# A change to a kernel

A Trainium2 kernel in raw Bass. Each change is traced through the code before it is run; then its result is given, and at the end why.

## The inputs

From the reference program:

~~~python
kernel_name = 'mk_seq_preln_d2_jaxref_r8_2044e9'
~~~

The reference program's inputs, by name, type and shape:

~~~text
L0_attn_hidden_states: float32 [8, 256, 128]
L0_attn_W_qkv: float32 [2048, 128]
L0_attn_conv_w: float32 [2048, 1, 4]
L0_attn_W_z: float32 [1024, 128]
L0_attn_W_b: float32 [16, 128]
L0_attn_W_a: float32 [16, 128]
L0_attn_dt_bias: float32 [16]
L0_attn_A_log: float32 [16]
L0_attn_norm_weight: float32 [64]
L0_attn_W_out: float32 [128, 1024]
L0_ffn_gate_w: float32 [8, 128]
L0_ffn_gate_b: float32 [8]
L0_ffn_w1: float32 [8, 128, 176]
L0_ffn_b1: float32 [8, 176]
L0_ffn_w3: float32 [8, 128, 176]
L0_ffn_b3: float32 [8, 176]
L0_ffn_w2: float32 [8, 176, 128]
L0_ffn_b2: float32 [8, 128]
L0_ffn_sw1: float32 [128, 176]
L0_ffn_sb1: float32 [176]
L0_ffn_sw3: float32 [128, 176]
L0_ffn_sb3: float32 [176]
L0_ffn_sw2: float32 [176, 128]
L0_ffn_sb2: float32 [128]
L1_attn_ln1_g: float32 [128]
L1_attn_ln1_b: float32 [128]
L1_attn_ln2_g: float32 [128]
L1_attn_ln2_b: float32 [128]
L1_attn_Wqkv: float32 [128, 384]
L1_attn_Wo: float32 [128, 128]
L1_attn_W1: float32 [128, 512]
L1_attn_b1: float32 [512]
L1_attn_W2: float32 [512, 128]
L1_attn_b2: float32 [128]
L1_ffn_shared_up: float32 [1, 128, 512]
L1_ffn_shared_down: float32 [1, 512, 128]
L1_ffn_routed_up: float32 [8, 128, 512]
L1_ffn_routed_down: float32 [8, 512, 128]
L1_ffn_router_w: float32 [128, 8]
~~~

## The kernel

This version passes the check below. Parts that the changes do not touch are left out, as marked.

~~~python
from contextlib import ExitStack
import numpy as np
import concourse.bass as bass
from concourse import mybir
F32 = mybir.dt.float32
BF16 = mybir.dt.bfloat16
ALU = mybir.AluOpType
ACT = mybir.ActivationFunctionType
X_AXIS = mybir.AxisListType.X
XY_AXIS = mybir.AxisListType.XY
P = 128
SEQS, SEQ = 8, 256
CH = SEQ // P
PAIRS, G = SEQS // 2, 2 * CH
KH, VH, DH = 8, 16, 64
QK_TILES, V_TILES = 4, 8
MIX = 2 * QK_TILES + V_TILES
NP = MIX // 2
TAPS = 4
BATCH = 4
NB = VH // BATCH
BLOCK = 32
QUADS = P // BLOCK
HEADS = CH * VH
# ... lines 25 to 28 left out
AH, AD, AP = 16, 8, 32
# ... lines 30 to 43 left out
S_UNITS = tuple((sq, c, g0, AG if c == 0 else AG // 2) for sq in range(2) for c, g0 in ((0, 0), (1, 0), (1, 2)))
T_UNITS = tuple((sq, kc, g0, AG // 2 if kc == 0 else AG) for sq in range(2) for kc, g0 in ((0, 0), (0, 2), (1, 0)))
# ... lines 46 to 53 stand in the diff
ARENA = 44032
AT_MIX, AT_REST = 11520, 13568
DVE_STEPS2 = 161
POOL_STEPS2 = 1
def constants():
# ... lines 59 to 67 left out
    for j in range(CH):
        for q, scale in enumerate((AD ** -0.5, 1.0)):
            at = (j * 2 + q) * AD
# ... lines 71 to 79 left out
    def did(self, instruction):
        self.n += 1
        instruction.then_inc(self.sem, 1)
# ... lines 83 to 85 left out
def program(nc, t, out):
    with ExitStack() as ctx:
# ... lines 88 to 92 left out
        ident, ident0 = con[:, C_ID:C_ID + P], con[:, C_ID0:C_ID0 + P]
# ... lines 94 to 116 left out
        x_in = sb("x_in", [P, CH, P])
        x_res = sb("x_res", [P, CH, P])
# ... lines 119 to 125 left out
        def carve(phase, shape, at=None):
            n = int(np.prod(shape))
            if at is None:
                at = taken[phase]
# ... lines 130 to 136 left out
        at = carve(1, [HEADS, P])
        atc = carve(1, [HEADS, BLOCK])
        inv = carve(1, [BLOCK, BLOCK])
        inv_tmp = carve(1, [256])
        tt = carve(1, [HEADS, 2 * BLOCK])
        xs32 = carve(1, [HEADS, BLOCK])
        xs64 = carve(1, [HEADS, DH])
        assert taken[1] == AT_MIX
        uc = atc
# ... lines 146 to 153 left out
        w_mix = carve(1, [MIX * P])
        w1 = carve(1, [UP0 * P], at=AT_MIX)
        assert taken[1] == AT_REST
        w_z = carve(1, [VH * DH])
        w_out = carve(1, [V_TILES, P])
        mix_qk = [carve(1, [2 * QK_TILES, SEQ]) for _ in range(2)]
        mix_v = carve(1, [V_TILES, SEQ])
        hz = carve(1, [CH, VH, DH])
        hT3 = carve(1, [3, SEQ])
# ... lines 163 to 189 left out
        hzT = w_eps[:, :, :].rearrange("p (m a) d -> p m (a d)", a=2)
# ... lines 191 to 226 left out
        ps = ctx.enter_context(nc.psum_tensor("ps", [P, 8, 512], F32))
# ... lines 228 to 247 left out
        def after(engine, name, count):
            if count > 0:
                engine.wait_ge(s[name], count)
# ... lines 251 to 262 left out
        def conv_tile(f, m):
            return mix_qk[f % 2][:, m, :] if m < 2 * QK_TILES else mix_v[:, m - 2 * QK_TILES, :]
# ... lines 265 to 267 left out
        def _(sp):
# ... lines 269 to 271 left out
            sp.dma_start(w_mix, t["w_mix"]).then_inc(s["w_a_in"], 16)
            sp.dma_start(w_z, t["w_z"]).then_inc(s["w_a_in"], 16)
            sp.dma_start(w_out[:, :, :], t["w_out"]).then_inc(s["w_a_in"], 16)
            sp.dma_start(x_in[:, :, :], tokens(t["x"], 0)).then_inc(s["x_loaded"], 16)
            for it in range(-2, SEQS):
                has_i, has_n, has_f = stages(it)
# ... lines 278 to 280 left out
                if has_i:
                    sp.wait_ge(s["x_updated"], CH * (it + 1))
                    sp.dma_start(tokens(out, it), x_res[:, :, :]).then_inc(s["x1_stored"], 16)
                    if it + 1 < SEQS:
                        sp.dma_start(x_in[:, :, :], tokens(t["x"], it + 1)).then_inc(s["x_loaded"], 16)
                if it + 2 == SEQS - 1:
                    sp.wait_ge(s["mix_psum"], NP * SEQS)
                    sp.dma_start(w1, t["w1"]).then_inc(s["w1_in"], 16)
                if it + 1 == SEQS - 1:
                    sp.wait_ge(s["b64_psum"], 4 * SEQS)
                    sp.wait_ge(s["um_blocks"], QUADS * SEQS)
# ... lines 292 to 299 left out
            sp.wait_ge(s["x1_stored"], 16 * SEQS)
# ... lines 301 to 310 left out
        def _(pool):
# ... lines 312 to 320 left out
            pool.dma_start(w2r[DH:DH + H1R, 1:E:2, :], t["w2r"][DH:DH + H1R, 0:E // 2, :]).then_inc(s["w_b_in"], 16)
# ... lines 322 to 331 left out
            pool.memset(tt[:, :, :], 0.0).then_inc(s["setup_pool"], 1)
# ... lines 333 to 356 left out
            for it in range(-2, SEQS):
                has_i, has_n, has_f = stages(it)
# ... lines 359 to 378 left out
            def pair_layers(it, more):
# ... lines 380 to 389 left out
                pool.tensor_tensor(x2[:, :, :], x2[:, :, :], h_tok[:, :, :], ALU.add).then_inc(s["h_pool"], 1)
# ... lines 391 to 401 left out
        def _(act):
# ... lines 403 to 417 left out
            def turned_norm(f):
                act.wait_ge(s["d_hT_psum"], f + 1)
                after(act, "z_psum", 4 * (f - 2))
                act.activation(hT3[:, f % 3, :], ps[:, 3, 0:SEQ], ACT.Copy).then_inc(s["d_hT_ready"], 1)
            def exponentials(f):
                act.wait_ge(s["exp_in_ready"], f + 1)
                after(act, "logdec_ready", f)
                act.activation(exp_out[:, :, :], exp_in[:, :, :], ACT.Exp).then_inc(s["exp_done"], 1)
            def decays(f):
                act.wait_ge(s["logdec_ready"], f + 1)
                after(act, "arow_psum", CH * NB * (f - 1))
                act.activation(decay[f % 2][:, :, :], log_decay[:, :, :], ACT.Exp).then_inc(s["decay_ready"], 1)
            def seed(f, p):
                act.wait_ge(s["mix_psum"], NP * f + p + 1)
                if p == 0:
                    after(act, "qs_psum", 2 * (f - 1))
                if p == QK_TILES:
# ... lines 435 to 441 stand in the diff
                if p < QK_TILES:
                    both = mix_qk[f % 2][:, 2 * p:2 * p + 2, :]
                else:
                    both = mix_v[:, 2 * p - 2 * QK_TILES:2 * p - 2 * QK_TILES + 2, :]
                act.activation(both, both, ACT.Silu).then_inc(s["qk_silu" if p < QK_TILES else "v_silu"], 1)
            def v_tokens(n, c, j):
                act.wait_ge(s["vtok_psum"], 4 * n + 2 * c + j + 1)
                after(act, "e_psum", 4 * n)
                act.activation(v_tok[:, c, 8 * j:8 * (j + 1), :], ps[:, 3 + j, :].rearrange("p (a b) -> p a b", b=DH),
                               ACT.Copy).then_inc(s["vtok_ready"], 1)
# ... lines 452 to 456 left out
            def diagonal_blocks(n, c):
                hs = slice(VH * c, VH * (c + 1))
                act.wait_ge(s["at_ready"], CH * NB * n + NB * (c + 1))
                after(act, "b32_psum", 2 * n)
                after(act, "um_blocks", QUADS * n)
                for q in range(QUADS):
                    r = slice(BLOCK * q, BLOCK * (q + 1))
                    act.activation(atc[r, hs, :], at[r, hs, r], ACT.Copy).then_inc(s["atc_ready"], 1)
# ... lines 465 to 471 stand in the diff
                act.activation(tt[BLOCK:2 * BLOCK, :, BLOCK:2 * BLOCK], tt[BLOCK:2 * BLOCK, :, 0:BLOCK], ACT.Copy)\
                    .then_inc(s["t2_ready"], 1)
            def unit_blocks(n, q):
                act.wait_ge(s["uc_ready"], n + 1)
                after(act, "e_psum", 4 * n)
                r = slice(BLOCK * q, BLOCK * (q + 1))
                act.activation(um[r, :, r], uc[r, :, :], ACT.Copy).then_inc(s["um_blocks"], 1)
            def merged32(n, c):
# ... lines 480 to 486 stand in the diff
                act.activation(um[0:32, hs, 32:64], src[0:32], ACT.Copy).then_inc(s["u32_ready"], 1)
            def solved64(n, c, g):
                hs = slice(VH * c + 8 * g, VH * c + 8 * (g + 1))
                act.wait_ge(s["a64_psum"], 4 * n + 2 * c + g + 1)
                after(act, "b64_psum", 4 * n)
                act.activation(xs64[64:128, hs, :], ps[64:128, LEVEL64[2 * c + g], :].rearrange("p (h d) -> p h d", d=DH), ACT.Copy)\
                    .then_inc(s["x64_ready"], 1)
            def merged64(n, c, g):
                hs = slice(VH * c + 8 * g, VH * c + 8 * (g + 1))
                act.wait_ge(s["b64_psum"], 4 * n + 2 * c + g + 1)
                act.activation(um[0:64, hs, 64:128], ps[0:64, MERGE64[2 * c + g], :].rearrange("p (h d) -> p h d", d=DH), ACT.Copy)\
                    .then_inc(s["u64_ready"], 1)
            def solutions(i, c):
                if c == 0:
                    after(act, "o_psum", 4 * i)
                else:
                    act.wait_ge(s["o_psum"], 4 * i + 2)
                    act.wait_ge(s["we_ready"], NB * (i + 1))
                for g in range(2):
                    act.wait_ge(s["e_psum"], 4 * i + 2 * c + g + 1)
                    act.activation(eps[:, 8 * g:8 * (g + 1), :], ps[:, 5 + g, :].rearrange("p (a b) -> p a b", b=DH), ACT.Copy)\
                        .then_inc(s["e_ready"], 1)
            def gate(i, c, j):
# ... lines 510 to 516 stand in the diff
                after(act, "qs_psum", 2 * i)
                act.activation(state[:, :, :], ps[:, 6, :].rearrange("p (a b) -> p a b", b=P), ACT.Copy)\
                    .then_inc(s["s_ready"], 1)
            def squares(i, c):
                act.wait_ge(s["hz_ready"], 4 * i + 2 * (c + 1))
                after(act, "o_var", CH * i + c)
                act.activation(hsq[:, :, :], hz[:, c, :, :], ACT.Square).then_inc(s["hz_sq"], 1)
            def turned_heads(i, c, j):
                act.wait_ge(s["hzT_psum"], 4 * i + 2 * c + j + 1)
                if c == 0:
# ... lines 527 to 533 stand in the diff
                i, n, f = it, it + 1, it + 2
                if has_i:
                    solutions(i, 0)
                    gate(i, 0, 0)
                    gate(i, 0, 1)
                if has_f:
                    turned_norm(f)
# ... lines 541 to 569 stand in the diff
                    solved32(n, 1)
# ... lines 571 to 608 stand in the diff
                act.wait_ge(s["hT_psum"], i * N_HT + 1)
                act.activation(hT0, ps[:, 7, :], ACT.Copy).then_inc(s["hT_ready"], 1)
            def pair_layers(it, more):
                def transpose_out(k, gb=None):
                    act.wait_ge(s["hT_psum"], it * N_HT + k + 1)
                    src = ps[:, 7, :]
                    if gb is None:
                        act.activation(hT, src, ACT.Copy).then_inc(s["hT_ready"], 1)
# ... lines 617 to 666 left out
                act.activation(a_outT, ps[:, 4, :], ACT.Copy).then_inc(s["aoT_ready"], 1)
# ... lines 668 to 686 left out
        def _(pe):
            pe.wait_ge(s["consts_in"], 16)
            pe.wait_ge(s["setup_pool"], 3)
            pe.wait_ge(s["setup_dve"], 2)
            pe.wait_ge(s["w_a_in"], 64)
            pe.wait_ge(s["norm_scaled"], 1)
            def turn_norm(i, f, has_i):
                pe.wait_ge(s["d_h_ready"], f + 1)
                if has_i:
                    pe.wait_ge(s["z_done"], 4 * i + 1)
                else:
                    after(pe, "conv_done", NP * f)
                for c in range(CH):
                    mm = pe.transpose(ps[:, 3, c * P:(c + 1) * P], h_tok[:, c, :], ident)
# ... lines 701 to 707 left out
            def turn_decay(n):
                pe.transpose(ps[0:VH, 4, P:2 * P], decay[n % 2][:, 1, :], ident).then_inc(s["decT_psum"], 1)
            def turn_gamma(n):
# ... lines 711 to 719 stand in the diff
                    pe.wait_ge(s["d_hT_ready"], f + 1)
# ... lines 721 to 749 stand in the diff
                    mm = pe.matmul(ps[:, k % 2, h * P:(h + 1) * P], decay[n % 2][:, c, v:v + 1].to_broadcast([P, P]), ident0,
                                   start=True, stop=True)
                mm.then_inc(s["arow_psum"], 1)
            def key_products(n, k):
                c, b = k // NB, k % NB
# ... lines 755 to 760 stand in the diff
                    m, r = khead(2 * b + g)
                    mm = pe.matmul(ps[:, 2, 2 * P * g:2 * P * (g + 1)].rearrange("p (q n) -> p q n", q=2),
                                   mix_qk[n % 2][r:r + DH, QK_TILES + m, cs], mix_qk[n % 2][r:r + DH, m::QK_TILES, cs],
                                   start=True, stop=True)
                mm.then_inc(s["kk_psum"], 1)
            def v_tokens(i, n, f, c, j, has_i):
                if c == 0 and j == 0:
                    pe.wait_ge(s["v_silu"], (NP - QK_TILES) * (n + 1))
                    if has_i:
                        pe.wait_ge(s["z_done"], 4 * (i + 1))
                    else:
                        pe.wait_ge(s["d_hT_ready"], f + 1)
                elif c == 0:
                    pe.wait_ge(s["gam_ready"], n + 1)
                else:
                    pe.wait_ge(s["vtok_ready"], 4 * n + j + 1)
                for m in range(4):
                    mm = pe.transpose(ps[:, 3 + j, m * P:(m + 1) * P], mix_v[:, 4 * j + m, c * P:(c + 1) * P], ident)
                mm.then_inc(s["vtok_psum"], 1)
            def k_tokens(n):
                pe.wait_ge(s["vtok_ready"], 4 * n + 3)
# ... lines 782 to 796 stand in the diff
                    pe.wait_ge(s["uc_ready"], n + 1)
                pe.wait_ge(s["x32_ready"], 2 * n + c + 1)
# ... lines 799 to 809 stand in the diff
                for h in range(8):
                    v = VH * c + 8 * g + h
                    mm = pe.matmul(ps[64:128, LEVEL64[2 * c + g], DH * h:DH * (h + 1)], at[0:64, v, 64:128], tt[0:64, v, :],
                                   start=True, stop=True)
                mm.then_inc(s["a64_psum"], 1)
            def merge64(n, c, g):
                if c == 0 and g == 0:
                    pe.wait_ge(s["um_blocks"], QUADS * n + 2)
                pe.wait_ge(s["x64_ready"], 4 * n + min(2 * c + g + 2, 4))
                if c == 1 and g == 1:
                    pe.wait_ge(s["u64_ready"], 4 * n + 1)
                for h in range(8):
                    v = VH * c + 8 * g + h
                    mm = pe.matmul(ps[0:64, MERGE64[2 * c + g], DH * h:DH * (h + 1)], xs64[64:128, v, :], um[64:128, v, 64:128],
                                   start=True, stop=True)
                mm.then_inc(s["b64_psum"], 1)
            def solve(i, c):
                for g in range(2):
# ... lines 828 to 837 stand in the diff
                        v = 8 * g + h
                        mm = pe.matmul(ps[:, 5 + g, h * DH:(h + 1) * DH], um[:, VH * c + v, :], v_tok[:, c, v, :],
                                       start=True, stop=True)
                    mm.then_inc(s["e_psum"], 1)
# ... lines 842 to 847 stand in the diff
                        v = 8 * g + h
                        mm = pe.matmul(ps[:, (7, 5)[g], h * DH:(h + 1) * DH], dm[i % 2][:, VH * c + v, :], eps[:, v, :],
                                       start=True, stop=True)
                    mm.then_inc(s["o_psum"], 1)
            def end_state(i):
                pe.wait_ge(s["ktok_ready"], i + 1)
                for k in range(KH):
                    m, r = khead(k)
                    if k % 2 == 0:
                        pe.wait_ge(s["we_ready"], NB * i + k // 2 + 1)
                    mm = pe.matmul(ps[r:r + DH, 6, m * P:(m + 1) * P], k_tok[:, m, r:r + DH],
                                   w_eps[:, 2 * k:2 * k + 2, :].rearrange("p a b -> p (a b)"), start=True, stop=True)
                mm.then_inc(s["s_psum"], 1)
            def from_state(i, first, banks, frees, done):
                for g in range(2):
                    pe.wait_ge(s[frees[g][0]], frees[g][1])
                    for m in range(QK_TILES):
                        r = DH * g
# ... lines 866 to 900 stand in the diff
                if has_n:
                    decay_rows(n, 2)
                    key_products(n, 1)
                if has_i:
                    gate(i, f, has_f, 0, 0)
# ... lines 906 to 930 stand in the diff
                    turn_gamma(n)
# ... lines 932 to 993 stand in the diff
                    mm = pe.transpose(ps[:, 7, c * P:(c + 1) * P], h_tok[:, c, :], ident)
                mm.then_inc(s["hT_psum"], 1)
            def pair_layers(it, more):
                def turn_tokens(k, src, ln):
# ... lines 998 to 1197 left out
        def _(dve):
            dve.wait_ge(s["consts_in"], 16)
            dve.tensor_copy(ident_bf[:, :], ident).then_inc(s["setup_dve"], 1)
# ... lines 1201 to 1209 left out
            def norm_before(me, src, chunks, prefix):
# ... lines 1211 to 1218 left out
                dve.tensor_scalar(var_eps[:, lo:hi], mv[:, lo:hi, 1], 1e-5, None, ALU.add).then_inc(s[prefix + "ln_var"], 1)
# ... lines 1220 to 1234 left out
            def convolve(me, f, p):
                dve.wait_ge(s["seeded"], f * MIX + 2 * p + 2)
                for sh in range(1, TAPS):
                    if sh > 1:
                        me.settle()
# ... lines 1240 to 1246 stand in the diff
                ins.then_inc(s["conv_done"], 1)
            def exponents(me, i):
                dve.wait_ge(s["ba_psum"], i + 1)
                after(dve, "exp_done", i)
# ... lines 1251 to 1254 left out
                dve.scalar_tensor_tensor(exp_in[:, :, VH:2 * VH], pre[:, :, :], -1.0, pre[:, :, :], ALU.mult, ALU.min)\
                    .then_inc(s["exp_in_ready"], 1)
            def log_decays(me, i, part):
# ... lines 1258 to 1292 left out
            def scan(me, n, k):
                heads = slice(BATCH * k, BATCH * (k + 1))
                dve.wait_ge(s["diag_ready"], CH * NB * n + k + 1)
                dve.wait_ge(s["arow_psum"], CH * NB * n + k + 1)
                d = dm[n % 2][:, heads, :].rearrange("p h n -> p (h n)")
                dve.tensor_tensor_scan(d, ps[:, k % 2, :], d, 0.0, ALU.mult, ALU.add).then_inc(s["scan_done"], 1)
                if k < NB:
                    if k == 0:
                        after(dve, "we_ready", NB * (n - 1))
                    dve.wait_ge(s["scan_done"], CH * NB * n + k + 1)
                    me.did(dve.tensor_copy(w_last[n % 2][:, heads], dm[n % 2][:, heads, P - 1]))
            def products(me, n, k):
                heads = slice(BATCH * k, BATCH * (k + 1))
                dve.wait_ge(s["kk_psum"], CH * NB * n + k + 1)
                dve.wait_ge(s["scan_done"], CH * NB * n + k + 1)
# ... lines 1308 to 1315 left out
                dve.tensor_tensor(d, qk[:, :, 0:1, :].to_broadcast([P, 2, 2, P]), d, ALU.mult).then_inc(s["pt_ready"], 1)
            def gamma(me, n):
                dve.wait_ge(s["decT_psum"], n + 1)
                after(dve, "gam_psum", n)
                me.did(dve.tensor_copy(decT[:, :], ps[0:VH, 4, P:2 * P]))
                me.settle()
                dve.tensor_tensor_scan(gamT[0:VH, :], decT[:, :], zerosT[:, :], 1.0, ALU.mult, ALU.add)\
                    .then_inc(s["gamT_ready"], 1)
# ... lines 1324 to 1333 stand in the diff
                    me.did(dve.tensor_tensor(tmp, inv[:, j + 1:BLOCK, j:j + 1].to_broadcast([P, rows, j]),
# ... lines 1335 to 1340 stand in the diff
                    .then_inc(s["tt_ready"], 1)
                dve.transpose(uc.rearrange("p b i -> p i b"), inv).then_inc(s["uc_ready"], 1)
            g16 = over_last(gam[:, :], DH)
            def halves(bank):
                return ps[:, bank, :].rearrange("p (h d) -> p h d", d=DH)
            def gated(me, i, c, g):
                hs = slice(8 * g, 8 * (g + 1))
                if g == 0:
                    dve.wait_ge(s["z_done"], 4 * i + 2 * (c + 1))
# ... lines 1350 to 1355 left out
                dve.scalar_tensor_tensor(hz[:, c, hs, :], o, -DH ** -0.5, hz[:, c, hs, :], ALU.mult, ALU.mult)\
                    .then_inc(s["hz_ready"], 1)
            def sum_squares(me, i, c):
                dve.wait_ge(s["hz_sq"], CH * i + c + 1)
                me.did(dve.tensor_reduce(ssq[:, :], hsq[:, :, :], X_AXIS, ALU.add))
                me.settle()
                dve.tensor_scalar(ssq[:, :], ssq[:, :], 1.0 / DH, 1e-6, ALU.mult, ALU.add).then_inc(s["o_var"], 1)
            def normalise(i, c):
                dve.wait_ge(s["o_rstd_ready"], CH * i + c + 1)
                dve.tensor_tensor(hz[:, c, :, :], hz[:, c, :, :], over_last(o_rstd[:, :], DH), ALU.mult)\
                    .then_inc(s["hn_ready"], 1)
            def residual(i, c):
                if c == 0:
# ... lines 1369 to 1375 stand in the diff
                    hs = slice(8 * g, 8 * (g + 1))
                    dve.wait_ge(s["ks_psum"], 2 * i + g + 1)
                    me.did(dve.tensor_tensor(kstate[:, hs, :], halves((7, 5)[g]), g16[:, hs, :], ALU.mult))
                    me.settle()
                    dve.tensor_tensor(v_tok[:, 1, hs, :], v_tok[:, 1, hs, :], kstate[:, hs, :], ALU.add)\
                        .then_inc(s["r_ready"], 1)
            def query_state(me, i):
                for g in range(2):
                    hs = slice(8 * g, 8 * (g + 1))
                    dve.wait_ge(s["qs_psum"], 2 * i + g + 1)
# ... lines 1386 to 1388 left out
            for it in range(-2, SEQS):
                has_i, has_n, has_f = stages(it)
# ... lines 1391 to 1407 left out
                if has_n:
                    scan(me, n, 4)
                    products(me, n, 3)
                if has_f:
                    exponents(me, f)
                if has_n:
# ... lines 1414 to 1448 stand in the diff
                    convolve(me, f, 1)
                if has_i:
                    normalise(i, 1)
                if has_f:
                    for p in range(2, NP - 1):
# ... lines 1454 to 1464 left out
            def pair_layers(it, more):
# ... lines 1466 to 1511 left out
                for k, i in enumerate(UP_ORDER):
# ... lines 1513 to 1515 left out
                    dve.scalar_tensor_tensor(prod[(k // 2) % 2][:, k % 2, :], ps[:, 2 * (k % 3), :], b1[:, i:i + 1],
                                             gate3[k % 4], ALU.add, ALU.mult).then_inc(s["prod_ready"], 1)
# ... lines 1518 to 1681 left out
~~~

## The check

Each version is built for the chip and then run in the instruction-level simulator with its race detector on. The run must end, and the outputs must be finite and agree with the reference within bounds. A version can fail by a data race, a semaphore race, a deadlock, NaN or inf, wrong values, a read of memory that it has not written, or a refusal by the build. The simulator fills memory that was never written with NaN and refuses most reads of bytes that still belong to an earlier tile.

## Change 1, to the kernel above

~~~diff
--- before.py
+++ after.py
@@ -46,8 +46,10 @@
 UNITS = len(S_UNITS)
 N_UP = HT1 * (E + 2)
 N_DOWN = E + 2
-LEVEL64 = (2, 0, 1, 2)
-MERGE64 = (0, 1, 2, 0)
+LEVEL32 = (7, 5)
+LEVEL64 = (6, 7, 5, 6)
+MERGE64 = (7, 5, 6, 7)
+PAIR_BANK = (0, 1, 2, 4, 3, 4, 3, 4)
 UP_ORDER = (*range(E, E + 4), *range(E), E + 4, E + 5)
 AHEAD = 4
 DOWN0 = (4, 0, 2, 4)
@@ -435,7 +437,7 @@
                     after(act, "vtok_psum", 4 * f)
                 for j in range(2):
                     m = 2 * p + j
-                    act.activation(conv_tile(f, m), ps[:, 4 - p % 2, j * SEQ:(j + 1) * SEQ], ACT.Copy,
+                    act.activation(conv_tile(f, m), ps[:, PAIR_BANK[p], j * SEQ:(j + 1) * SEQ], ACT.Copy,
                                    scale=conv_w[:, m, TAPS - 1:TAPS]).then_inc(s["seeded"], 1)
             def silu(f, p):
                 act.wait_ge(s["conv_done"], NP * f + p + 1)
@@ -465,7 +467,7 @@
             def solved32(n, c):
                 act.wait_ge(s["a32_psum"], 2 * n + c + 1)
                 after(act, "b32_psum", 2 * n)
-                act.activation(xs32[:, VH * c:VH * (c + 1), :], ps[:, c, :].rearrange("p (h d) -> p h d", d=BLOCK), ACT.Copy)\
+                act.activation(xs32[:, VH * c:VH * (c + 1), :], ps[:, LEVEL32[c], :].rearrange("p (h d) -> p h d", d=BLOCK), ACT.Copy)\
                     .then_inc(s["x32_ready"], 1)
             def second_block(n):
                 act.wait_ge(s["tt_ready"], n + 1)
@@ -480,7 +482,7 @@
                 hs = slice(VH * c, VH * (c + 1))
                 act.wait_ge(s["b32_psum"], 2 * n + c + 1)
                 after(act, "e_psum", 4 * n)
-                src = ps[:, c, :].rearrange("p (h d) -> p h d", d=BLOCK)
+                src = ps[:, LEVEL32[c], :].rearrange("p (h d) -> p h d", d=BLOCK)
                 act.wait_ge(s["t2_ready"], n + 1)
                 act.activation(tt[32:64, hs, 0:32], src[32:64], ACT.Copy)
                 act.activation(um[64:96, hs, 96:128], src[64:96], ACT.Copy)
@@ -510,7 +512,7 @@
                 act.wait_ge(s["z_psum"], 4 * i + 2 * c + j + 1)
                 after(act, "hzT_psum", 4 * (i - 1) + 2 * c + 2)
                 act.activation(hz[:, c, 8 * j:8 * (j + 1), :],
-                               ps[:, (3 if c == 1 else 3 + j), :].rearrange("p (a b) -> p a b", b=DH), ACT.Silu)\
+                               ps[:, 3 + j, :].rearrange("p (a b) -> p a b", b=DH), ACT.Silu)\
                     .then_inc(s["z_done"], 1)
             def end_state(i):
                 act.wait_ge(s["s_psum"], i + 1)
@@ -527,7 +529,7 @@
                     act.wait_ge(s["r_ready"], 2 * (i + 1))
                 else:
                     act.wait_ge(s["y_psum"], CH * i + 1)
-                act.activation(hzT[:, 4 * j:4 * (j + 1), :], ps[:, 6 + j, :].rearrange("p (a b) -> p a b", b=P),
+                act.activation(hzT[:, 4 * j:4 * (j + 1), :], ps[:, (6 if c == 0 else 5 + j), :].rearrange("p (a b) -> p a b", b=P),
                                ACT.Copy).then_inc(s["hzT_ready"], 1)
             for it in range(-2, SEQS):
                 has_i, has_n, has_f = stages(it)
@@ -541,29 +543,31 @@
                 if has_i:
                     end_state(i)
                     squares(i, 0)
+                if has_n:
+                    diagonal_blocks(n, 0)
+                if has_f:
+                    exponentials(f)
+                if has_n:
+                    diagonal_blocks(n, 1)
+                if has_i:
+                    solutions(i, 1)
+                if has_f:
+                    decays(f)
+                if has_i:
                     gate(i, 1, 0)
                     gate(i, 1, 1)
-                if has_n:
-                    diagonal_blocks(n, 0)
-                if has_f:
-                    exponentials(f)
-                if has_i:
-                    solutions(i, 1)
-                if has_n:
-                    diagonal_blocks(n, 1)
-                if has_f:
-                    decays(f)
                 if has_n:
                     for c in range(CH):
                         for j in range(2):
                             v_tokens(n, c, j)
                     k_tokens(n)
-                if has_f:
-                    seed(f, 0)
-                    seed(f, 1)
                 if has_i:
                     turned_heads(i, 0, 0)
                     turned_heads(i, 0, 1)
+                if has_f:
+                    for p in range(5):
+                        seed(f, p)
+                if has_i:
                     squares(i, 1)
                 if has_n:
                     solved32(n, 0)
@@ -571,38 +575,36 @@
                     second_block(n)
                     merged32(n, 0)
                     merged32(n, 1)
-                if has_f:
-                    seed(f, 2)
-                if has_n:
                     unit_blocks(n, 2)
                     unit_blocks(n, 3)
                     solved64(n, 0, 0)
                     solved64(n, 0, 1)
+                if has_f:
+                    seed(f, 5)
+                if has_n:
                     solved64(n, 1, 0)
-                if has_f:
-                    seed(f, 3)
-                if has_n:
                     solved64(n, 1, 1)
                     unit_blocks(n, 0)
                     unit_blocks(n, 1)
                     merged64(n, 0, 0)
+                if has_f:
+                    seed(f, 6)
+                if has_n:
                     merged64(n, 0, 1)
-                if has_f:
-                    seed(f, 4)
-                if has_n:
                     merged64(n, 1, 0)
+                if has_f:
+                    silu(f, 0)
+                    silu(f, 1)
+                    seed(f, 7)
+                if has_n:
                     merged64(n, 1, 1)
+                if has_f:
+                    silu(f, 2)
+                    silu(f, 3)
                 if has_i:
                     turned_heads(i, 1, 0)
                     turned_heads(i, 1, 1)
                 if has_f:
-                    seed(f, 5)
-                    silu(f, 0)
-                    silu(f, 1)
-                    seed(f, 6)
-                    silu(f, 2)
-                    silu(f, 3)
-                    seed(f, 7)
                     for p in range(QK_TILES, NP):
                         silu(f, p)
             def turned_first(i):
@@ -690,6 +692,9 @@
             pe.wait_ge(s["setup_dve"], 2)
             pe.wait_ge(s["w_a_in"], 64)
             pe.wait_ge(s["norm_scaled"], 1)
+            for bank in LEVEL32:
+                for h in range(BATCH):
+                    pe.transpose(ps[:, bank, h * P:(h + 1) * P], ident, ident)
             def turn_norm(i, f, has_i):
                 pe.wait_ge(s["d_h_ready"], f + 1)
                 if has_i:
@@ -711,9 +716,8 @@
                 pe.wait_ge(s["gamT_ready"], n + 1)
                 pe.transpose(ps[:, 4, 2 * P:3 * P], gamT[:, :], ident).then_inc(s["gam_psum"], 1)
             def gate(i, f, has_f, c, j):
-                bank = 3 if c == 1 else 3 + j
                 if c == 0:
-                    after(pe, "conv_done", min(NP * (i + 2), NP * SEQS) - j)
+                    after(pe, "conv_done", min(NP * (i + 2), NP * SEQS) - 1 + j)
                     after(pe, "vtok_ready", 4 * (i + 1))
                     after(pe, "ktok_ready", i + 1)
                 elif j == 0 and has_f:
@@ -721,29 +725,35 @@
                 elif j == 0:
                     pe.wait_ge(s["z_done"], 4 * i + 1)
                 else:
-                    pe.wait_ge(s["z_done"], 4 * i + 3)
-                pe.matmul(ps[:, bank, :], hT3[:, i % 3, c * P:(c + 1) * P], w_z[:, 512 * j:512 * (j + 1)],
+                    pe.wait_ge(s["z_done"], 4 * i + 2)
+                    after(pe, "gam_ready", min(i + 2, SEQS))
+                pe.matmul(ps[:, 3 + j, :], hT3[:, i % 3, c * P:(c + 1) * P], w_z[:, 512 * j:512 * (j + 1)],
                           start=True, stop=True).then_inc(s["z_psum"], 1)
             def project(f, p, n, has_n):
-                if p >= 2:
+                if p >= 5:
                     pe.wait_ge(s["conv_done"], NP * f + p - 1)
-                elif has_n and p == 0:
-                    pe.wait_ge(s["vtok_ready"], 4 * n + 4)
-                elif has_n:
+                elif not has_n:
+                    pe.wait_ge(s["exp_in_ready"], f + 1)
+                elif p < 2:
+                    pe.wait_ge(s["scan_done"], CH * NB * n + p + 7)
+                elif p == 2:
+                    pe.wait_ge(s["pt_ready"], CH * NB * (n + 1))
+                elif p == 3:
+                    pe.wait_ge(s["vtok_ready"], 4 * (n + 1))
+                else:
                     pe.wait_ge(s["ktok_ready"], n + 1)
-                else:
-                    pe.wait_ge(s["exp_in_ready"], f + 1)
                 for j in range(2):
                     m = 2 * p + j
-                    mm = pe.matmul(ps[:, 4 - p % 2, j * SEQ:(j + 1) * SEQ], w_mix[:, m * P:(m + 1) * P], hT3[:, f % 3, :],
+                    mm = pe.matmul(ps[:, PAIR_BANK[p], j * SEQ:(j + 1) * SEQ], w_mix[:, m * P:(m + 1) * P], hT3[:, f % 3, :],
                                    start=True, stop=True)
                 mm.then_inc(s["mix_psum"], 1)
             def decay_rows(n, k):
                 c, b = k // NB, k % NB
                 if k == 0:
                     pe.wait_ge(s["decay_ready"], n + 1)
-                    after(pe, "u64_ready", 4 * n)
-                if k >= 2:
+                if k < 2:
+                    pe.wait_ge(s["conv_done"], NP * n + k + 1)
+                else:
                     pe.wait_ge(s["scan_done"], CH * NB * n + k - 1)
                 for h in range(BATCH):
                     v = BATCH * b + h
@@ -755,6 +765,7 @@
                 cs = slice(c * P, (c + 1) * P)
                 if k == 0:
                     pe.wait_ge(s["qk_silu"], QK_TILES * (n + 1))
+                    pe.wait_ge(s["conv_done"], NP * n + 3)
                 else:
                     pe.wait_ge(s["pt_ready"], CH * NB * n + k)
                 for g in range(2):
@@ -782,15 +793,16 @@
                 for m in range(QK_TILES):
                     mm = pe.transpose(ps[:, 3, m * P:(m + 1) * P], mix_qk[n % 2][:, QK_TILES + m, 0:P], ident)
                 mm.then_inc(s["ktok_psum"], 1)
-            def solve32(n, c):
+            def solve32(i, n, c, has_i):
                 if c == 0:
                     pe.wait_ge(s["tt_ready"], n + 1)
+                if has_i:
+                    pe.wait_ge(s["hz_ready"], 4 * i + 3 + c)
                 for h in range(VH):
                     v = VH * c + h
-                    pe.matmul(ps[32:64, c, BLOCK * h:BLOCK * (h + 1)], at[0:32, v, 32:64], tt[0:32, v, 0:32],
-                              start=True, stop=True)
-                    mm = pe.matmul(ps[96:128, c, BLOCK * h:BLOCK * (h + 1)], at[64:96, v, 96:128], tt[64:96, v, 0:32],
-                                   start=True, stop=True)
+                    o = slice(BLOCK * h, BLOCK * (h + 1))
+                    pe.matmul(ps[32:64, LEVEL32[c], o], at[0:32, v, 32:64], tt[0:32, v, 0:32], start=True, stop=True)
+                    mm = pe.matmul(ps[96:128, LEVEL32[c], o], at[64:96, v, 96:128], tt[64:96, v, 0:32], start=True, stop=True)
                 mm.then_inc(s["a32_psum"], 1)
             def merge32(n, c):
                 if c == 0:
@@ -799,11 +811,13 @@
                 for h in range(VH):
                     v = VH * c + h
                     o = slice(BLOCK * h, BLOCK * (h + 1))
-                    pe.matmul(ps[0:32, c, o], xs32[32:64, v, :], uc[32:64, v, :], start=True, stop=True)
-                    pe.matmul(ps[64:96, c, o], xs32[96:128, v, :], uc[96:128, v, :], start=True, stop=True)
-                    mm = pe.matmul(ps[32:64, c, o], uc[32:64, v, :], xs32[32:64, v, :], start=True, stop=True)
+                    pe.matmul(ps[0:32, LEVEL32[c], o], xs32[32:64, v, :], uc[32:64, v, :], start=True, stop=True)
+                    pe.matmul(ps[64:96, LEVEL32[c], o], xs32[96:128, v, :], uc[96:128, v, :], start=True, stop=True)
+                    mm = pe.matmul(ps[32:64, LEVEL32[c], o], uc[32:64, v, :], xs32[32:64, v, :], start=True, stop=True)
                 mm.then_inc(s["b32_psum"], 1)
-            def solve64(n, c, g):
+            def solve64(i, n, c, g, has_i):
+                if c == 0 and g == 0 and has_i:
+                    pe.wait_ge(s["x_updated"], CH * i + 1)
                 pe.wait_ge(s["u32_ready"], 2 * n + (1 if c == 0 else 2))
                 if c == 1 and g == 1:
                     pe.wait_ge(s["x64_ready"], 4 * n + 1)
@@ -828,10 +842,11 @@
                     if c == 0 and g == 0:
                         pe.wait_ge(s["u64_ready"], 4 * (i + 1))
                         pe.wait_ge(s["vtok_ready"], 4 * (i + 1))
-                        after(pe, "x_updated", CH * i)
+                        after(pe, "hzT_ready", 4 * i - 1)
+                    if c == 0 and g == 1:
                         after(pe, "hzT_ready", 4 * i)
                     if c == 1:
-                        pe.wait_ge(s["r_ready"], 2 * i + (2 if g == 0 else 2))
+                        pe.wait_ge(s["r_ready"], 2 * (i + 1))
                         if g == 1:
                             pe.wait_ge(s["qs_done"], 2 * i + 1)
                     for h in range(8):
@@ -842,6 +857,8 @@
             def outputs(i, c):
                 for g in range(2):
                     pe.wait_ge(s["e_ready"], 4 * i + 2 * c + g + 1)
+                    if c == 0 and g == 0:
+                        after(pe, "x_updated", CH * i)
                     if c == 1 and g == 0:
                         pe.wait_ge(s["qs_done"], 2 * i + 2)
                     for h in range(8):
@@ -866,35 +883,37 @@
                         mm = pe.matmul(ps[:, banks[g], m * P:(m + 1) * P], mix_qk[i % 2][r:r + DH, first + m, P:2 * P],
                                        state[r:r + DH, m, :], start=True, stop=True)
                     mm.then_inc(s[done], 1)
-            def turn_heads(i, c, j):
+            def turn_heads(i, n, c, j, has_n):
                 if j == 0:
                     pe.wait_ge(s["hn_ready"], CH * i + c + 1)
                 if c == 0 and j == 0:
                     pe.wait_ge(s["e_ready"], 4 * (i + 1))
-                if c == 0 and j == 1:
-                    pe.wait_ge(s["hz_ready"], 4 * i + 3)
-                if c == 1:
-                    pe.wait_ge(s["hzT_ready"], 4 * i + j + 1)
-                for m in range(4):
-                    at_m = 8 * j + 2 * m
-                    mm = pe.transpose(ps[:, 6 + j, m * P:(m + 1) * P],
-                                      hz[:, c, at_m:at_m + 2, :].rearrange("p a b -> p (a b)"), ident)
-                mm.then_inc(s["hzT_psum"], 1)
-            def project_out(i, c):
-                pe.wait_ge(s["hzT_ready"], 4 * i + 2 * (c + 1))
-                if c == 0:
+                elif c == 0:
+                    pe.wait_ge(s["hzT_ready"], 4 * i + 1)
+                elif has_n:
+                    pe.wait_ge(s["u64_ready"], 4 * n + 2 + j)
+                elif j == 0:
                     pe.wait_ge(s["hz_ready"], 4 * (i + 1))
                 else:
                     pe.wait_ge(s["x_updated"], CH * i + 1)
+                for m in range(4):
+                    at_m = 8 * j + 2 * m
+                    mm = pe.transpose(ps[:, (6 if c == 0 else 5 + j), m * P:(m + 1) * P],
+                                      hz[:, c, at_m:at_m + 2, :].rearrange("p a b -> p (a b)"), ident)
+                mm.then_inc(s["hzT_psum"], 1)
+            def project_out(i, n, c, has_n):
+                pe.wait_ge(s["hzT_ready"], 4 * i + 2 * (c + 1))
+                if c == 1 and has_n:
+                    pe.wait_ge(s["u64_ready"], 4 * (n + 1))
+                if c == 1:
+                    pe.wait_ge(s["hz_ready"], 4 * i + 3)
                 for m in range(V_TILES):
-                    mm = pe.matmul(ps[:, 5, 0:P], hzT[:, m, :], w_out[:, m, :], start=(m == 0), stop=(m == V_TILES - 1))
+                    mm = pe.matmul(ps[:, 6 + c, 0:P], hzT[:, m, :], w_out[:, m, :], start=(m == 0), stop=(m == V_TILES - 1))
                 mm.then_inc(s["y_psum"], 1)
             for it in range(-2, SEQS):
                 has_i, has_n, has_f = stages(it)
                 i, n, f = it, it + 1, it + 2
                 if has_n:
-                    decay_rows(n, 0)
-                    decay_rows(n, 1)
                     key_products(n, 0)
                 if has_i:
                     solve(i, 0)
@@ -906,25 +925,20 @@
                     gate(i, f, has_f, 0, 1)
                 if has_f:
                     turn_norm(i, f, has_i)
-                if has_i:
-                    outputs(i, 0)
                 if has_n:
                     decay_rows(n, 3)
                     key_products(n, 2)
                 if has_i:
+                    outputs(i, 0)
                     pe.wait_ge(s["z_done"], 4 * i + 2)
                 if has_f:
                     beta_decay(f)
                 if has_n:
                     turn_decay(n)
-                if has_i:
-                    end_state(i)
-                if has_n:
                     decay_rows(n, 4)
                     key_products(n, 3)
                 if has_i:
-                    gate(i, f, has_f, 1, 0)
-                    gate(i, f, has_f, 1, 1)
+                    end_state(i)
                 if has_n:
                     decay_rows(n, 5)
                     key_products(n, 4)
@@ -932,62 +946,62 @@
                 if has_i:
                     pe.wait_ge(s["s_ready"], i + 1)
                     from_state(i, QK_TILES, (7, 5), (("hz_ready", 4 * i + 1), ("hz_ready", 4 * i + 2)), "ks_psum")
-                    from_state(i, 0, (6, 7), (("s_ready", i + 1), ("r_ready", 2 * i + 1)), "qs_psum")
                 if has_n:
                     decay_rows(n, 6)
                     key_products(n, 5)
                 if has_i:
-                    solve(i, 1)
+                    from_state(i, 0, (6, 7), (("s_ready", i + 1), ("r_ready", 2 * i + 1)), "qs_psum")
                 if has_n:
                     decay_rows(n, 7)
                     key_products(n, 6)
-                if has_i:
+                    key_products(n, 7)
+                if has_i:
+                    solve(i, 1)
+                    gate(i, f, has_f, 1, 0)
+                    gate(i, f, has_f, 1, 1)
                     outputs(i, 1)
                 if has_n:
-                    key_products(n, 7)
                     for c in range(CH):
                         for j in range(2):
                             v_tokens(i, n, f, c, j, has_i)
                     k_tokens(n)
-                if has_f:
-                    project(f, 0, n, has_n)
-                    project(f, 1, n, has_n)
-                if has_i:
-                    turn_heads(i, 0, 0)
-                    turn_heads(i, 0, 1)
-                    project_out(i, 0)
-                if has_n:
-                    solve32(n, 0)
-                    solve32(n, 1)
+                if has_i:
+                    turn_heads(i, n, 0, 0, has_n)
+                    turn_heads(i, n, 0, 1, has_n)
+                if has_f:
+                    for p in range(5):
+                        project(f, p, n, has_n)
+                if has_i:
+                    project_out(i, n, 0, has_n)
+                if has_n:
+                    solve32(i, n, 0, has_i)
+                    solve32(i, n, 1, has_i)
                     merge32(n, 0)
                     merge32(n, 1)
-                if has_f:
-                    project(f, 2, n, has_n)
-                if has_n:
-                    solve64(n, 0, 0)
-                    solve64(n, 0, 1)
-                    solve64(n, 1, 0)
-                if has_f:
-                    project(f, 3, n, has_n)
-                if has_n:
-                    solve64(n, 1, 1)
+                    solve64(i, n, 0, 0, has_i)
+                    solve64(i, n, 0, 1, has_i)
+                if has_f:
+                    project(f, 5, n, has_n)
+                if has_n:
+                    solve64(i, n, 1, 0, has_i)
+                    solve64(i, n, 1, 1, has_i)
                     merge64(n, 0, 0)
+                if has_f:
+                    project(f, 6, n, has_n)
+                if has_n:
                     merge64(n, 0, 1)
-                if has_f:
-                    project(f, 4, n, has_n)
-                if has_n:
                     merge64(n, 1, 0)
+                if has_f:
+                    project(f, 7, n, has_n)
+                if has_n:
                     merge64(n, 1, 1)
-                if has_i:
-                    turn_heads(i, 1, 0)
-                    turn_heads(i, 1, 1)
-                if has_f:
-                    project(f, 5, n, has_n)
-                if has_i:
-                    project_out(i, 1)
-                if has_f:
-                    project(f, 6, n, has_n)
-                    project(f, 7, n, has_n)
+                if has_f:
+                    decay_rows(f, 0)
+                    decay_rows(f, 1)
+                if has_i:
+                    turn_heads(i, n, 1, 0, has_n)
+                    turn_heads(i, n, 1, 1, has_n)
+                    project_out(i, n, 1, has_n)
             def turn_first(i):
                 pe.wait_ge(s["h_ready"], i * N_LN + 1)
                 for c in range(G):
@@ -1240,7 +1254,7 @@
                     for j in range(2):
                         m = 2 * p + j
                         ins = dve.scalar_tensor_tensor(
-                            conv_tile(f, m)[:, sh:SEQ], ps[:, 4 - p % 2, j * SEQ:(j + 1) * SEQ - sh],
+                            conv_tile(f, m)[:, sh:SEQ], ps[:, PAIR_BANK[p], j * SEQ:(j + 1) * SEQ - sh],
                             conv_w[:, m, TAPS - 1 - sh:TAPS - sh], conv_tile(f, m)[:, sh:SEQ], ALU.mult, ALU.add)
                         if sh < TAPS - 1:
                             me.did(ins)
@@ -1324,10 +1338,11 @@
             def gamma_tokens(n):
                 dve.wait_ge(s["gam_psum"], n + 1)
                 dve.tensor_copy(gam[:, :], ps[:, 4, 2 * P:2 * P + VH]).then_inc(s["gam_ready"], 1)
-            def invert(me, n):
-                dve.wait_ge(s["atc_ready"], 2 * QUADS * (n + 1))
-                me.did(dve.transpose(inv, atc[:, :, :].rearrange("p b i -> p i b")))
-                for j in range(1, BLOCK - 1):
+            def steps_of_inverse(me, n, first, last):
+                if first == 0:
+                    dve.wait_ge(s["atc_ready"], 2 * QUADS * (n + 1))
+                    me.did(dve.transpose(inv, atc[:, :, :].rearrange("p b i -> p i b")))
+                for j in range(max(first, 1), last):
                     rows = BLOCK - 1 - j
                     tmp = inv_tmp[:, 0:rows * j].rearrange("p (i c) -> p i c", c=j)
                     me.settle()
@@ -1335,6 +1350,7 @@
                                              inv[:, j:j + 1, 0:j].to_broadcast([P, rows, j]), ALU.mult))
                     me.settle()
                     me.did(dve.tensor_tensor(inv[:, j + 1:BLOCK, 0:j], inv[:, j + 1:BLOCK, 0:j], tmp, ALU.add))
+            def turned_inverse(me, n):
                 me.did(dve.memset(inv.rearrange("p i j -> p (i j)")[:, 0:BLOCK * BLOCK:BLOCK + 1], 1.0))
                 me.settle()
                 dve.transpose(tt[:, :, 0:BLOCK].rearrange("p b j -> p j b"), inv.rearrange("p i j -> p j i"))\
@@ -1369,7 +1385,7 @@
                     after(dve, "x1_stored", 16 * i)
                     dve.wait_ge(s["x_loaded"], 16 * i + 16)
                 dve.wait_ge(s["y_psum"], CH * i + c + 1)
-                dve.tensor_tensor(x_res[:, c, :], ps[:, 5, 0:P], x_in[:, c, :], ALU.add)\
+                dve.tensor_tensor(x_res[:, c, :], ps[:, 6 + c, 0:P], x_in[:, c, :], ALU.add)\
                     .then_inc(s["x_updated"], 1)
             def take_state(me, i):
                 for g in range(2):
@@ -1414,35 +1430,39 @@
                     gamma(me, n)
                     scan(me, n, 5)
                     products(me, n, 4)
+                    scan(me, n, 6)
+                if has_f:
+                    log_decays(me, f, 0)
                 if has_i:
                     take_state(me, i)
                 if has_n:
-                    scan(me, n, 6)
                     products(me, n, 5)
-                if has_f:
-                    log_decays(me, f, 0)
+                    scan(me, n, 7)
                 if has_i:
                     query_state(me, i)
                 if has_n:
-                    scan(me, n, 7)
                     products(me, n, 6)
-                if has_i:
-                    sum_squares(me, i, 0)
-                if has_f:
-                    log_decays(me, f, 1)
-                if has_n:
                     products(me, n, 7)
                     gamma_tokens(n)
                 if has_f:
+                    log_decays(me, f, 1)
                     log_decays(me, f, 2)
                 if has_i:
+                    sum_squares(me, i, 0)
                     normalise(i, 0)
+                if has_n:
+                    steps_of_inverse(me, n, 0, 14)
+                if has_i:
                     gated(me, i, 1, 0)
                     gated(me, i, 1, 1)
                 if has_n:
-                    invert(me, n)
+                    steps_of_inverse(me, n, 14, 23)
                 if has_i:
                     sum_squares(me, i, 1)
+                if has_n:
+                    steps_of_inverse(me, n, 23, BLOCK - 1)
+                    turned_inverse(me, n)
+                if has_i:
                     residual(i, 0)
                 if has_f:
                     convolve(me, f, 0)
~~~

### Trace

1. The diff in order.
 - Constants: LEVEL32=(7,5), LEVEL64=(6,7,5,6), MERGE64=(7,5,6,7), PAIR_BANK=(0,1,2,4,3,4,3,4).
 - ACT: `seed` reads PAIR_BANK; `solved32` and `merged32` read LEVEL32; the gate reads bank 3+j; `turned_heads` reads bank 6 for c=0 and 5+j for c=1; the main order changes.
 - PE: eight added setup transposes into banks 7 and 5; new waits in gate, project, decay_rows, key_products, solve32, solve64, solve, outputs, turn_heads and project_out; new order, with decay_rows(f,0/1) at the end of an iteration.
 - DVE: convolve on PAIR_BANK; `invert` split in three; residual reads bank 6+c; new order.

2. Setup transposes. `ident` is F32 and so is `ps`, and PE has already waited for `consts_in` and `setup_pool`. They write 4×128 columns, a whole bank. Purpose: merged32 reads partition ranges of a bank, while solved32 reads all 128 partitions although solve32 writes only 32:64 and 96:128; the transposes initialise the rest. The next PE write there is in queue order. In it=-2 ACT and DVE touch neither bank before PE. Closed.

3. Projections, it=-2 (f=0, no n). p<5 waits `exp_in_ready>=1`. Banks 0, 1, 2, 4, 3. Bank 4 (p=3) and bank 3 (p=4): is bank 3 free of turn_norm's output? `turned_norm` precedes `exponentials` on ACT, and beta_decay needs `d_hT_ready>=1`; exp_in is computed after `ba_psum`. Whether beta_decay's bank has another later reader (log_decays) lies in left-out lines; the exponents read `ba_psum`. Closed as far as the printed lines show. p=5 (bank 4) waits conv_done>=4, pair 3 done: right. p=6 (bank 3) waits 5, pair 4: right. p=7 (bank 4) waits 6, pair 5: right.

4. decay_rows(f,0) then (f,1) at the iteration's end. They wait `decay_ready>=f+1`, set by decays(f) on ACT earlier in the same iteration, and conv_done >= NP*f+1 and +2, so banks 0 and 1 are released by pairs 0 and 1. Seeds of those banks precede the convolutions. Does a decay_rows wait close a cycle? Convolutions need seeds, which ACT issues up to 7 in this iteration. Seed 7 follows `silu(f,1)`, which needs conv_done 2; fine. Next iteration scan(n,0) reads bank 0 after `arow_psum`. `decays` guards `after(arow_psum, CH*NB*(f-1))`: decay[f%2] last read by decay_rows(f-2), 8*(f-1) increments in total. But `turn_decay(n)` also reads decay[n%2]; it lies before decay_rows(n,4) in PE order. Closed.

5. key_products(n,0), bank 2: waits conv_done NP*n+3 and all qk_silu. project p=2 at it writes bank 2 after pt_ready 8*(n+1). Good. Projects p=0,1 wait scan_done 8n+7, 8n+8: scan k=6 used bank 0, k=7 bank 1. Good.

6. Bank 3/4 chain, full iteration. gate(i,c=0,j=0) writes bank 3 after conv_done 8(i+2)-1, that is pair 6 of f'=i+1 done (bank 3); j=1 writes bank 4 after 8(i+2), pair 7. Right. For i=7 the min gives 64-1+j; conv totals 64, satisfied. turn_norm writes bank 3 after z_done 4i+1. turn_decay and gamma use bank 4 after z_done 4i+2. gate(1,0): the has_f line waits an unprinted condition, presumably d_hT_ready; else z_done 4i+1. But beta_decay also writes one of these banks: its location is left out. gate(1,1) writes bank 4 after z_done 4i+2 and gam_ready min(i+2,8)=n+1. If beta_decay's output lies in bank 4, its DVE reader exponents comes before gamma_tokens on DVE. Readers of bank 4 end with gamma_tokens. Closed. v_tokens(n,0,0) waits z_done 4(i+1), both gates. vtok c=0 j=1 waits gam_ready. c=1 waits vtok_ready 4n+j+1. k_tokens bank 3 waits vtok 4n+3. project p=3 (bank 4) waits vtok 4(n+1); p=4 (bank 3) waits ktok. Right.

7. Deadlock trace: gate(1,1) needs gam_ready, on DVE after products 7; products 7 needs key_products(7), issued before solve(i,1) on PE. ACT: diagonal_blocks(n,1) needs at_ready from DVE's products (left out), which wait for kk_psum. Then solutions(i,1) needs o_psum 4i+2 and e_psum; solve(i,1) needs r_ready and qs_done 2i+1, from query_state on DVE before products 6. Solutions before gate on ACT, and PE solve before gate: no cycle. PE outputs(i,1) needs e_ready, after gates; fine. DVE normalise(i,0) precedes inverse; gated(i,1) needs z_done 4i+4 and outputs(1): ACT gate follows decays(f), which needs log_decays: DVE part 2 is earlier. squares(i,0) on ACT comes early. `exponentials(f)` on ACT sits before diagonal_blocks(n,1): DVE exponents(f) comes before gamma. Closed.

8. turn_heads(i,0,0) writes bank 6 after e_ready 4(i+1), which covers solutions' reads of bank 6 (5+g, g=1). (0,1) waits hzT_ready 4i+1. ACT's turned_heads(0,0) waits per its left line `r_ready`; hzT WAR by project_out(i-1,1) covers through r_ready or y_psum. project_out(i,0) writes bank 6 after hzT_ready 4i+2. residual(i,0) reads it; solve64(0,0) writes LEVEL64[0]=6 after x_updated 2i+1. Right. DVE residual(i,0) precedes convolve; uc_ready precedes residual, no cycle.

9. solve32 c=0 bank 7: outputs(1) g=0 used bank 7, read by gated(1,0), hz_ready 4i+3. c=1 bank 5: hz_ready 4i+4. Right. solve64(0,1): bank 7 after u32_ready 2n+1, which is merged32(n,0). The u32_ready increment belongs to the last of three activations on strict FIFO ACT. (1,0) bank 5 with 2n+2. (1,1) bank 6 after x64 4n+1. merge64(0,0): bank 7 after x64 4n+2. (0,1): bank 5, x64 4n+3. (1,0): bank 6, 4n+4. (1,1): bank 7 with u64 4n+1. Right.

10. ACT/PE/DVE order over this tail. ACT: seeds 0..4, squares(i,1), solved32..., solved64(0,0),(0,1), seed 5, ... Seed 5 needs project 5, needing conv_done 4; convolve p=3 needs seed 3. Convolve order on DVE: residual(i,0), convolve 0, 1, normalise(i,1), 2..6, then 7 (partly left out). normalise(i,1) needs o_rstd from o_var, sum_squares(i,1), hz_sq from squares(i,1) on ACT before solved32. Seeds 0..4 precede squares: seeds need projects issued before project_out(0). Does the DVE inverse need anything after? sum_squares(i,1) sits mid-inverse and needs squares(i,1), which waits hz_ready 4(i+1) from gated(i,1), ahead of sum_squares(i,1) on DVE, and stands behind seeds 0..4 on ACT, behind project p=4 on ktok_ready: those seeds and project p=4 are upstream of the inverse. No cycle.

11. Seed p=0 `after qs_psum 2(f-1)`: from_state(i) gives 2(i+1)=2(f-1). It is issued earlier. Seed p=QK_TILES waits vtok_psum 4f, i.e. 4(n+1): satisfied. mix_v is overwritten by seed 4; k_tokens reads mix_qk[n%2], distinct from f%2. Closed.

12. turn_heads(1,0): bank 5 after u64 4n+2 (merged64(0,1)); (1,1): bank 6 after 4n+3. project_out(i,1): bank 7 after u64 4(n+1). ACT merged64(1,1) precedes turned_heads(1). Without n (i=7): bank 5 after hz_ready 4(i+1), bank 6 after x_updated 2i+1, bank 7 after hz_ready 4i+3. Right. ACT turned_heads(1,*) waits y_psum 2i+1, and PE issues project_out(0) earlier.

13. Next iteration: solve(i,0), bank 5 waits hzT_ready 4i-1 (turned (1,0) of i-1), bank 6 waits 4i; outputs(0) bank 7 waits x_updated 2i, residual(i-1,1). outputs g=1 uses bank 5 after e_ready 4i+1 and e_ready 4i+2 in order; solutions g=0 read bank 5. e_ready 4i+c... g=1 waits 4i+2, fine. end_state bank 6: e_ready 4i+2 covers it in PE order, since outputs(0) precedes end_state.

14. outputs(i,0) was moved after turn_norm, decay_rows 3 and key_products 2. Does DVE gated(i,0) come before something PE needs there? decay_rows(3) needs scan_done 8n+2, key_products(2) needs pt_ready 8n+2; gated(i,0) sits in left-out DVE lines 1391 to 1407, before scan 4. PE needs only products 1 before outputs(i,0), so a gated(i,0) placed after products 2 finds its input. scan 4 needs decay_rows(4), now issued after outputs and before end_state; key_products(3) needs products 2. The left-out lines do not show where gated(i,0) stands, so this point rests on plausible placement only.

15. from_state around the scans. key_products(5) needs products 4, before take_state. scan 6 before take_state needs decay_rows(6), issued after the ks products, whose waits are hz_ready and s_ready. query_state needs the qs products, issued before decay_rows(7), which needs only scan 5; products 6 and key_products(7) follow in matching order. log_decays(f,0) needs exponentials, which follow diagonal_blocks(n,0), fed by products 0..3. No cycle.

16. Split inverse. Ranges 1..13, 14..22, 23..30 cover the old range(1,31), each step settles first, and the final memset touches only the diagonal. The work between them touches hz, qstate, hsq, ssq and PSUM, none of it `inv`.

17. Weighing. The riskiest new access is project_out's bank move to 6 and 7 with solve64 reusing bank 6; `pe.wait_ge(s["x_updated"], CH * i + 1)` closes it, and bank 7 closes by `u64_ready` 4(n+1). The decay rows at the iteration's end close by the conv_done waits. No fault appears in printed lines; the remaining risk is unseen Pool and DVE order. The forecast is a pass.

Verdict before the run: it passes the check (chance of passing: 82 in 100).

### Result

The version passed the check. It also gave the right result on a Trainium2 chip.

## Why change 1 passed

A near version read memory that it had not written, or went out of bounds:

~~~text
RuntimeError: Attempt to read data for psum tensor ps (id: 1) accessed memory that's partially uninitialized
~~~

From that version to this one:

~~~diff
--- before.py
+++ after.py
@@ -693,4 +693,7 @@
             pe.wait_ge(s["w_a_in"], 64)
             pe.wait_ge(s["norm_scaled"], 1)
+            for bank in LEVEL32:
+                for h in range(BATCH):
+                    pe.transpose(ps[:, bank, h * P:(h + 1) * P], ident, ident)
             def turn_norm(i, f, has_i):
                 pe.wait_ge(s["d_h_ready"], f + 1)
~~~

The place most easily broken is the move of the 32-level solve from banks 0 and 1 to `LEVEL32 = (7, 5)`. `solve32` writes only `ps[32:64, LEVEL32[c], o]` and `ps[96:128, LEVEL32[c], o]`, yet `solved32` copies `ps[:, LEVEL32[c], :]`, all 128 partitions. Partitions 0:32 and 64:96 must hold earlier data. Before the change, `decay_rows` had filled banks 0 and 1 on every partition, 4 blocks of 128 columns. In the first pass with `has_n` but no `has_i` (it=-1), none of the printed uses of banks 7 and 5 by `outputs`, `from_state`, `solve` or `turn_heads` has run.

The added loop closes this: `pe.transpose(ps[:, bank, h * P:(h + 1) * P], ident, ident)` for `BATCH` = 4 blocks fills 512 columns of both banks on all partitions. `solve32` follows on the same queue, and the PSUM page states that PE writes land in issue order; `a32_psum` then releases ACT.

The near version differs only by these three added lines, and its message reports a partially uninitialized read of `ps`. The message names no instruction; the first `solved32` is the likely reader. The rule against reading unwritten memory comes from the check and the message. The stale rows are copied into `xs32`, but `merge32` takes only 32:64 and 96:128 of it.

The trace in hindsight. Step 2 decided it: it names the transposes' purpose and the partial write of `solve32`. Its "merged32 reads partition ranges of a bank" is true but not the exposure: `merged32` is shown reading 32:64, 64:96 and 0:32, which `merge32` writes.

Step 6's bank for `beta_decay` was a guess, step 14 guessed where `gated(i,0)` stands, and step 7 leaned on unseen DVE lines. The pass settles these doubts for the simulator, and the chip gave the right result. Two details are false, though neither changes the forecast. Step 6 calls the `has_f` wait of `gate(1,0)` unprinted, but the kernel listing prints it between the parts that stand in the diff: `pe.wait_ge(s["d_hT_ready"], f + 1)`. Step 14 says that `outputs(i,0)` was moved after `turn_norm`, but it already followed `turn_norm`; it moved only past `decay_rows(n, 3)` and `key_products(n, 2)`.

To carry over. When a PSUM stage moves to other banks, compare the partitions its matmuls write with those its copy reads, and find who fills the rest on the first trip, before any other user of the new banks has run.
